# Extra Pool-engine work on a scratch buffer in the three gather layers

A Trainium2 kernel in raw Bass, reviewed for correctness before it was run.

## The reference

~~~python
import numpy as np
import jax
import jax.numpy as jnp
def _softmax(x, axis=-1):
    return jax.nn.softmax(x, axis=axis)
def _gelu(x):
    return jax.nn.gelu(x, approximate=True)
def _silu(x):
    return jax.nn.silu(x)
def _sigmoid(x):
    return jax.nn.sigmoid(x)
def _layernorm(x, axis=-1, eps=1e-05):
    m = jnp.mean(x, axis=axis, keepdims=True)
    v = jnp.var(x, axis=axis, keepdims=True)
    return (x - m) / jnp.sqrt(v + eps)
def _scatter_add(tgt, idx, src, axis=0):
    return tgt.at[idx].add(src)
def _segment_sum(src, seg, n):
    return jax.ops.segment_sum(src, seg, n)
kernel_name = 'mk_gnn_preln_d4_gnn_r8_d707d7'
def setup_inputs(seed: int=0):
    np.random.seed(seed)
    _w = jnp.asarray
    def _rec_inputs():
        import jax
        import jax.numpy as jnp
        _gk = jax.random.key(seed)
        x = -0.000202 + 1 * jax.random.normal(jax.random.fold_in(_gk, 1), (12500, 64), jnp.float32)
        src = jax.random.randint(jax.random.fold_in(_gk, 2), (400000,), 0, 12500, jnp.int32)
        dst = jnp.minimum((12500 * jax.random.uniform(jax.random.fold_in(_gk, 3), (400000,)) ** 2.0).astype(jnp.int32), 99999)
        _o = jnp.argsort(dst, stable=True)
        src = src[_o]
        dst = dst[_o]
        edge_attr_16 = 0.000312547 + 1.00004 * jax.random.normal(jax.random.fold_in(_gk, 12), (400000, 16), jnp.float32)
        edge_attr_64 = -6.74381e-05 + 0.999835 * jax.random.normal(jax.random.fold_in(_gk, 13), (400000, 64), jnp.float32)
        edge_type_16 = jax.random.randint(jax.random.fold_in(_gk, 15), (400000,), 0, 16, jnp.int32)
        edge_weight1 = jax.random.uniform(jax.random.fold_in(_gk, 16), (400000, 1), jnp.float32, 0.0, 1)
        return (x, src, dst, edge_attr_16, edge_attr_64, edge_type_16, edge_weight1)
    x, src, dst, edge_attr_16, edge_attr_64, edge_type_16, edge_weight1 = _rec_inputs()
    def _L0_gnn_setup():
        import jax, jax.numpy as jnp
        import numpy as np
        N_NODES = 12500
        N_EDGES = 400000
        IN_FEAT = 64
        OUT_FEAT = 64
        NUM_RELS = 16
        key = jax.random.key(seed)
        k1, k2, k3, k4, k5, k6 = jax.random.split(key, 6)
        h = jax.random.normal(k1, (N_NODES, IN_FEAT), dtype=jnp.float32)
        weight = jax.random.normal(k2, (NUM_RELS, IN_FEAT, OUT_FEAT), dtype=jnp.float32) * 0.1
        norm = jax.random.uniform(k3, (N_EDGES, 1), dtype=jnp.float32)
        src = jax.random.randint(k4, (N_EDGES,), 0, N_NODES, dtype=jnp.int32)
        dst = jax.random.randint(k5, (N_EDGES,), 0, N_NODES, dtype=jnp.int32)
        rel_type = jax.random.randint(k6, (N_EDGES,), 0, NUM_RELS, dtype=jnp.int32)
        return {'h': h, 'weight': weight, 'norm': norm, 'src': src, 'dst': dst, 'rel_type': rel_type}
    _L0_gnn_all = _L0_gnn_setup()
    _L0_gnn_in = {k: v for k, v in _L0_gnn_all.items() if k in ('weight',)}
    del _L0_gnn_all
    def _L1_gnn_setup():
        import jax, jax.numpy as jnp
        import numpy as np
        N_NODES = 6250
        N_EDGES = 156250
        D_NODE = 64
        D_EDGE = 64
        M_OUT = 64
        U_OUT = 64
        key = jax.random.key(seed)
        k1, k2, k3, k4, k5, k6 = jax.random.split(key, 6)
        H = jax.random.normal(k1, (N_NODES, D_NODE), dtype=jnp.float32)
        Xe = jax.random.normal(k2, (N_EDGES, D_EDGE), dtype=jnp.float32)
        id_Xe = jax.random.randint(k3, (2, N_EDGES), 0, N_NODES, dtype=jnp.int64)
        M_W = jax.random.normal(k4, (M_OUT, D_NODE + D_EDGE), dtype=jnp.float32) * 0.05
        M_b = jnp.zeros((M_OUT,), dtype=jnp.float32)
        U_W = jax.random.normal(k5, (U_OUT, D_NODE + M_OUT), dtype=jnp.float32) * 0.05
        U_b = jnp.zeros((U_OUT,), dtype=jnp.float32)
        return {'H': H, 'Xe': Xe, 'id_Xe': id_Xe, 'M_W': M_W, 'M_b': M_b, 'U_W': U_W, 'U_b': U_b}
    _L1_gnn_all = _L1_gnn_setup()
    _L1_gnn_in = {k: v for k, v in _L1_gnn_all.items() if k in ('M_W', 'M_b', 'U_W', 'U_b')}
    del _L1_gnn_all
    def _L2_gnn_setup():
        import jax, jax.numpy as jnp
        import numpy as np
        N_NODES = 6250
        N_EDGES = 100000
        D_IN = 64
        D_OUT = 64
        NUM_RELS = 16
        key = jax.random.key(seed)
        k1, k2, k3, k4, k5 = jax.random.split(key, 5)
        feat = jax.random.normal(k1, (N_NODES, D_IN), dtype=jnp.float32)
        weight = jax.random.normal(k2, (NUM_RELS, D_IN, D_OUT), dtype=jnp.float32) * 0.05
        src = jax.random.randint(k3, (N_EDGES,), 0, N_NODES, dtype=jnp.int32)
        dst = jax.random.randint(k4, (N_EDGES,), 0, N_NODES, dtype=jnp.int32)
        etypes = jax.random.randint(k5, (N_EDGES,), 0, NUM_RELS, dtype=jnp.int32)
        return {'feat': feat, 'weight': weight, 'src': src, 'dst': dst, 'etypes': etypes}
    _L2_gnn_all = _L2_gnn_setup()
    _L2_gnn_in = {k: v for k, v in _L2_gnn_all.items() if k in ('weight',)}
    del _L2_gnn_all
    def _L3_gnn_setup():
        import jax, jax.numpy as jnp
        import numpy as np
        N_NODES = 12500
        N_EDGES = 125000
        DIM = 64
        EDGE_DIM = 16
        LN_EPS = 1e-05
        key = jax.random.key(seed)
        ks = jax.random.split(key, 12)
        s = 1.0 / np.sqrt(DIM)
        se = 1.0 / np.sqrt(EDGE_DIM)
        return {'x': jax.random.normal(ks[0], (N_NODES, DIM), dtype=jnp.float32), 'edge_index': jax.random.randint(ks[1], (2, N_EDGES), 0, N_NODES, dtype=jnp.int64), 'edge_attr': jax.random.normal(ks[2], (N_EDGES, EDGE_DIM), dtype=jnp.float32), 'eps': jnp.asarray(0.0, dtype=jnp.float32), 'We': jax.random.uniform(ks[3], (EDGE_DIM, DIM), jnp.float32, -se, se), 'be': jax.random.uniform(ks[4], (DIM,), jnp.float32, -se, se), 'W1': jax.random.uniform(ks[5], (DIM, DIM), jnp.float32, -s, s), 'b1': jax.random.uniform(ks[6], (DIM,), jnp.float32, -s, s), 'W2': jax.random.uniform(ks[7], (DIM, DIM), jnp.float32, -s, s), 'b2': jax.random.uniform(ks[8], (DIM,), jnp.float32, -s, s), 'gamma': jnp.ones((DIM,), dtype=jnp.float32), 'beta': jnp.zeros((DIM,), dtype=jnp.float32)}
    _L3_gnn_all = _L3_gnn_setup()
    _L3_gnn_in = {k: v for k, v in _L3_gnn_all.items() if k in ('eps', 'We', 'be', 'W1', 'b1', 'W2', 'b2', 'gamma', 'beta')}
    del _L3_gnn_all
    return {'x': x, 'src': src, 'dst': dst, 'edge_attr_16': edge_attr_16, 'edge_attr_64': edge_attr_64, 'edge_type_16': edge_type_16, 'edge_weight1': edge_weight1, 'L0_gnn_weight': _L0_gnn_in['weight'], 'L1_gnn_M_W': _L1_gnn_in['M_W'], 'L1_gnn_M_b': _L1_gnn_in['M_b'], 'L1_gnn_U_W': _L1_gnn_in['U_W'], 'L1_gnn_U_b': _L1_gnn_in['U_b'], 'L2_gnn_weight': _L2_gnn_in['weight'], 'L3_gnn_eps': _L3_gnn_in['eps'], 'L3_gnn_We': _L3_gnn_in['We'], 'L3_gnn_be': _L3_gnn_in['be'], 'L3_gnn_W1': _L3_gnn_in['W1'], 'L3_gnn_b1': _L3_gnn_in['b1'], 'L3_gnn_W2': _L3_gnn_in['W2'], 'L3_gnn_b2': _L3_gnn_in['b2'], 'L3_gnn_gamma': _L3_gnn_in['gamma'], 'L3_gnn_beta': _L3_gnn_in['beta']}
def reference(x, src, dst, edge_attr_16, edge_attr_64, edge_type_16, edge_weight1, L0_gnn_weight, L1_gnn_M_W, L1_gnn_M_b, L1_gnn_U_W, L1_gnn_U_b, L2_gnn_weight, L3_gnn_eps, L3_gnn_We, L3_gnn_be, L3_gnn_W1, L3_gnn_b1, L3_gnn_W2, L3_gnn_b2, L3_gnn_gamma, L3_gnn_beta):
    import jax
    import jax.numpy as jnp
    def _L0_gnn_ref(h, weight, norm, src, dst, rel_type):
        import jax, jax.numpy as jnp
        import numpy as np
        N_NODES = 12500
        N_EDGES = 400000
        IN_FEAT = 64
        OUT_FEAT = 64
        NUM_RELS = 16
        n_nodes = h.shape[0]
        transformed = jnp.einsum('nd,rdo->nro', h, weight)
        msg = transformed[src, rel_type] * norm
        agg = jax.ops.segment_sum(msg, dst, num_segments=n_nodes)
        return jax.nn.relu(agg)
    def _L1_gnn_ref(H, Xe, id_Xe, M_W, M_b, U_W, U_b):
        import jax, jax.numpy as jnp
        import numpy as np
        N_NODES = 6250
        N_EDGES = 156250
        D_NODE = 64
        D_EDGE = 64
        M_OUT = 64
        U_OUT = 64
        features = H[id_Xe[0]]
        M_in = jnp.concatenate([features, Xe], axis=1)
        Y = jax.nn.relu(M_in @ M_W.T + M_b)
        Z = jax.ops.segment_sum(Y, id_Xe[1], num_segments=H.shape[0])
        U_in = jnp.concatenate([H, Z], axis=1)
        H_next = jax.nn.relu(U_in @ U_W.T + U_b)
        return H_next
    def _L2_gnn_ref(feat, weight, src, dst, etypes):
        import jax, jax.numpy as jnp
        import numpy as np
        N_NODES = 6250
        N_EDGES = 100000
        D_IN = 64
        D_OUT = 64
        NUM_RELS = 16
        num_rels = weight.shape[0]
        h_src = feat[src]
        msg = jnp.zeros((h_src.shape[0], weight.shape[2]), dtype=feat.dtype)
        for r in range(num_rels):
            mask = etypes == r
            msg = msg + h_src * mask[:, None].astype(feat.dtype) @ weight[r]
        out = jax.ops.segment_sum(msg, dst, num_segments=feat.shape[0])
        return out
    def _L3_gnn_ref(x, edge_index, edge_attr, eps, We, be, W1, b1, W2, b2, gamma, beta):
        import jax, jax.numpy as jnp
        import numpy as np
        N_NODES = 12500
        N_EDGES = 125000
        DIM = 64
        EDGE_DIM = 16
        LN_EPS = 1e-05
        i, j = (edge_index[0], edge_index[1])
        msg = x[j] + (edge_attr @ We + be)
        agg = jax.ops.segment_sum(msg, i, num_segments=x.shape[0])
        h = (1.0 + eps) * x + agg
        out = jax.nn.relu(h @ W1 + b1) @ W2 + b2
        mu = jnp.mean(out, axis=-1, keepdims=True)
        var = jnp.var(out, axis=-1, keepdims=True)
        return (out - mu) * jax.lax.rsqrt(var + LN_EPS) * gamma + beta
    edge_index = jnp.stack([src, dst])
    h = jnp.maximum(_layernorm(x, axis=-1), 0.0)
    x = x + _L0_gnn_ref(h, L0_gnn_weight, edge_weight1, src, dst, edge_type_16)
    h = jnp.maximum(_layernorm(x, axis=-1), 0.0)
    x = x + _L1_gnn_ref(h, edge_attr_64, edge_index, L1_gnn_M_W, L1_gnn_M_b, L1_gnn_U_W, L1_gnn_U_b)
    h = jnp.maximum(_layernorm(x, axis=-1), 0.0)
    x = x + _L2_gnn_ref(h, L2_gnn_weight, src, dst, edge_type_16)
    h = jnp.maximum(_layernorm(x, axis=-1), 0.0)
    x = x + _L3_gnn_ref(h, edge_index, edge_attr_16, L3_gnn_eps, L3_gnn_We, L3_gnn_be, L3_gnn_W1, L3_gnn_b1, L3_gnn_W2, L3_gnn_b2, L3_gnn_gamma, L3_gnn_beta)
    return x
_drawn_inputs = setup_inputs
def setup_inputs(seed=0):
    import zlib
    import numpy as np
    out = dict(_drawn_inputs(seed))
    spreads = {'L1_gnn_M_b': (0.0, 0.1),
     'L1_gnn_U_b': (0.0, 0.293),
     'L3_gnn_gamma': (1.0, 0.2),
     'L3_gnn_beta': (0.0, 0.718)}
    factors = {'L3_gnn_b1': 57.222, 'L3_gnn_b2': 26.544, 'edge_attr_16': 2.86, 'L3_gnn_We': 2.903}
    for name, (base, spread) in spreads.items():
        noise = np.random.default_rng([zlib.crc32(name.encode()), seed]).standard_normal(out[name].shape)
        drawn = base * np.exp(spread * noise) if base else spread * noise
        out[name] = jnp.asarray(drawn.astype(out[name].dtype))
    for name, factor in factors.items():
        out[name] = (out[name] * factor).astype(out[name].dtype)
    return out
~~~

## The kernel before

This version passed the check below.

Parts that the change does not touch are left out, as marked.

~~~python
from contextlib import ExitStack
import concourse.bass as bass
from concourse import mybir
F32 = mybir.dt.float32
BF16 = mybir.dt.bfloat16
I32 = mybir.dt.int32
ALU = mybir.AluOpType
ACT = mybir.ActivationFunctionType
AX = mybir.AxisListType
P = 128
N = 12500
E = 400000
D = 64
R = 16
FE = 16
NB = -(-N // P)
COLS = E // P
G = 8
RING = 4
TILES = -(-((E + NB * (P - 1)) // P) // (G * RING)) * G * RING
GROUPS = TILES // G
ITERS = GROUPS // RING
SLOTS = TILES * P
NPAD = NB * P
QT = 4
RING2 = 8
QUADS = -(-((E + NB * (QT * P - 1)) // (QT * P)) // (G // QT * RING2)) * (G // QT * RING2)
GROUPS2 = QUADS * QT // G
SLOTS2 = QUADS * QT * P
EPS = 1e-5
ARENA = 53200
R_GIDX, R_SRC, R_SLOT = 0, 1, 2
R_W, R_DSTL = 3, 4
R_ONE, R_EA, R_SRCL = 5, 6, 22
R_Q = 24
RW = 88
MW = D + 1 + FE
PARTS = 3
ROW = PARTS * MW + 1
SKIP = 1 << 20
CG = 5
SG = 5
SIT = COLS // (CG * SG)
RG = 6
AHEAD = 2
KEYS = 2
EQ = 3 * P
EW = EQ + CG * FE
WIDE = KEYS * NB
DV = 86
SPARE = -(-NB // G)
# ... lines 52 to 58 left out
class Semaphores:
    def __init__(self, nc):
        self.nc, self.taken = nc, []
    def __call__(self, name):
        self.taken.append(self.nc.alloc_semaphore(name=name))
# ... lines 64 to 75 left out
def build(nc, a, out):
    ctx = ExitStack()
    with ctx:
        sem = Semaphores(nc)
        rec = nc.dram_tensor("rec", (SLOTS + SPARE * G * P, RW), F32).ap()
        rec2 = nc.dram_tensor("rec2", (SLOTS2, ROW), BF16).ap()
        table = nc.dram_tensor("table", (NPAD, R * D), F32).ap()
        ptable = nc.dram_tensor("ptable", (NPAD, D), F32).ap()
        arena = ctx.enter_context(nc.sbuf_tensor("arena", [P, ARENA], F32))
# ... lines 85 to 95 left out
        psum = ctx.enter_context(nc.psum_tensor("psum", [P, 4096], F32))
# ... lines 97 to 129 left out
def starts_stage(nc, sem, a, b, psum, iotaf, ident, iotab, identb, ones, pidx, epsc, blkd, blks,
# ... lines 131 to 146 left out
    FULL = E // (G * P)
    FILLS = (GROUPS - FULL) * G + (GROUPS2 - FULL) * (G // QT)
# ... lines 149 to 153 left out
    TC, QC = ([(c, min(512, n - c)) for c in range(0, n, 512)] for n in (TILES, QUADS))
# ... lines 155 to 161 left out
    with nc.Block() as block:
        @block.sync
        def _(sp):
# ... lines 165 to 179 left out
            sp.wait_ge(s_filled, NB * 16)
        @block.gpsimd
        def _(pool):
            nc.gpsimd.iota(iotaf, [[1, P]], base=0, channel_multiplier=0, allow_small_or_imprecise_dtypes=True).then_inc(s_iota, 1)
            nc.gpsimd.iota(pidx, [[0, 1]], base=0, channel_multiplier=1, allow_small_or_imprecise_dtypes=True).then_inc(s_iota, 1)
            nc.gpsimd.iota(nums, [[1, NB + 1]], base=0, channel_multiplier=0, allow_small_or_imprecise_dtypes=True).then_inc(s_iota, 1)
            nc.gpsimd.iota(tio, [[1, TILES]], base=0, channel_multiplier=0, allow_small_or_imprecise_dtypes=True).then_inc(s_iota, 1)
        @block.scalar
        def _(act):
# ... lines 189 to 303 left out
def record_stage(nc, sem, a, b, psum, iotaf, ident, identb, epsc, ints, flts, srcl, keys, off, padq, lasts, x, rec, rec2, table):
# ... lines 305 to 338 left out
    TAKES = 3
    with nc.Block() as block:
# ... lines 341 to 479 left out
        def _(dve):
# ... lines 481 to 500 left out
            ORDERS = 6
# ... lines 502 to 533 left out
                        reduce(m, g)
                    if g == 1 and block:
                        dve.wait_ge(s_ht, i)
                        wait_earlier(dve, s_tm, i - 1)
                        v.tensor_copy(ht[0:D, :], ps_h).then_inc(s_hc, 1)
                    if g == 3 and block:
                        dve.wait_ge(s_tm, i)
                        wait_earlier(dve, s_out, (i - 1) * 16)
                        v.tensor_copy(tb[:, half:], ps_w[:, half:]).then_inc(s_tv, 1)
                if ranks:
                    order(i + 1)
            link(v.tensor_copy(nums, iotaf[:, 0:NB]))
            one_hots(0, 0)
            v.memset(wx2, 0.0).then_inc(s_z, 1)
            for g in range(SG):
                take(g, g, 0)
                one_hots(g + 1, (g + 1) % SG)
                take(g, g, 1)
                take(g, g, 2)
                reduce(g, g)
            order(0)
            for g in range(SG):
                last = v.memset(recs[g], 1.0)
            last.then_inc(s_const, 1)
            v.memset(x, 0.0).then_inc(s_z, 1)
            dve.wait_ge(s_const, 1)
            dve.wait_ge(s_w, 16 * (2 + CG))
            step(0, block=False)
            dve.wait_ge(s_x, 32)
            layer_norm(nc, dve, link, s_sum, s_std, 1, x, h, sq, small, True)
            step(1)
            with dve.Fori(2, NB + 1) as i:
                step(i)
            with dve.Fori(NB + 1, SIT - 2) as i:
                step(i, block=False)
            step(SIT - 2, block=False, ahead=False)
            step(SIT - 1, block=False, ranks=False)
        @block.gpsimd
        def _(pool):
            def step(i):
                for g in range(SG):
                    pool.wait_ge(s_av[g], i + 1)
                    pool.wait_ge(s_qv[g], i + 1)
                    pool.sem_inc(s_begun)
                    for j in range(CG):
                        nc.gpsimd.indirect_dma_start(rec, bass.IndirectOffsetOnAxis(ap=stage[g][:, j:j + 1], axis=0),
                                                     recs[g][:, j * RW:(j + 1) * RW], None).then_inc(s_sc[g], 16)
            peeled(pool, SIT, step)
            for g in range(SG):
                pool.wait_ge(s_sc[g], SIT * 16 * CG)
            pool.wait_ge(s_out, NB * 16)
LN_LINKS = 6
def layer_norm(nc, dve, link, s_sum, s_std, n, src, xc, sq, small, relu, blocks=NB):
    v = nc.vector
    s3 = src.rearrange("p (b f) -> p b f", f=D)
    c3, q3 = xc.rearrange("p (b f) -> p b f", f=D), sq.rearrange("p (b f) -> p b f", f=D)
    mean, var, rs = small
    wide = lambda t: t.rearrange("p (b o) -> p b o", o=1).to_broadcast([P, NB, D])
    link(v.tensor_reduce(mean, s3, AX.X, ALU.add))
    link(v.tensor_scalar(mean, mean, 1.0 / D, None, ALU.mult))
    link(v.tensor_tensor(c3, s3, wide(mean), ALU.subtract))
    link(v.tensor_tensor(sq, xc, xc, ALU.mult))
    v.tensor_reduce(var, q3, AX.X, ALU.add).then_inc(s_sum, 1)
    dve.wait_ge(s_std, n)
    link(v.reciprocal(rs, rs))
    if relu:
        link(v.scalar_tensor_tensor(c3, c3, 0.0, wide(rs), ALU.max, ALU.mult))
    else:
        link(v.tensor_tensor(c3, c3, wide(rs), ALU.mult))
def tables_stage(nc, sem, a, name, b, psum, identb, epsc, x, acc, h, how, weight, dest, hparts):
    width = weight.shape[1] if weight is not None else 0
    sq = b.take(NB * D)
    small = [b.take(NB) for _ in range(3)]
    w, wrest = (b.take(width) for _ in range(2))
    wparts = [b.take(width // 2, BF16) for _ in range(PARTS)]
    wmixed = b.take(width // 2, BF16)
    hb, ht = ([b.take(P, BF16) for _ in range(2)] for _ in range(2))
    tb = [b.take(width) for _ in range(2)]
    s_v, s_sum, s_std, s_h, s_w, s_wp = (sem(f"{name}_{n}") for n in ("v", "sum", "std", "h", "w", "wp"))
    s_hb, s_t, s_tc, s_mm, s_ca, s_cv, s_out = ([sem(f"{name}_{n}{k}") for k in range(2)] for n in ("hb", "t", "tc", "mm", "ca", "cv", "out"))
    s_begun = sem(f"{name}_begun")
    ps_t = [psum[:, 512 * k:512 * k + 2 * P] for k in range(2)]
    ps_m = [psum[:, 1024 + 1024 * k:1024 + 1024 * k + width] for k in range(2)]
    half = min(512, width)
    last_pair = NB // 2 - 1
    with nc.Block() as block:
        @block.sync
        def _(sp):
            if width:
                sp.dma_start(w[0:D, :], weight).then_inc(s_w, 16)
                sp.dma_start(w[D:P, :], weight).then_inc(s_w, 16)
                def step(i):
                    for k in range(2):
                        sp.wait_ge(s_ca[k], i + 1)
                        if width > 512:
                            sp.wait_ge(s_cv[k], i + 1)
                        sp.dma_start(dest[bass.ds(i * (2 * P) + k * P, P), :], tb[k]).then_inc(s_out[k], 16)
                peeled(sp, NB // 2, step)
                for k in range(2):
                    sp.wait_ge(s_out[k], 16 * (NB // 2))
        @block.gpsimd
        def _(pool):
            if width:
                pool.wait_ge(s_h, 1)
                def step(i):
                    for k in range(2):
                        wait_earlier(pool, s_t[k], i)
                        pool.sem_inc(s_begun)
                        at = i * (2 * PARTS * D) + k * PARTS * D
                        nc.gpsimd.tensor_copy(hb[k][:, 0:PARTS * D], hparts[:, bass.ds(at, PARTS * D)])
                        nc.gpsimd.tensor_copy(hb[k][:, PARTS * D:2 * P], hparts[:, bass.ds(at + 2 * D, D)]).then_inc(s_hb[k], 1)
                peeled(pool, NB // 2, step)
        @block.scalar
        def _(act):
            act.wait_ge(s_sum, 1)
            nc.scalar.activation(small[2], small[1], ACT.Sqrt, bias=epsc, scale=1.0 / D).then_inc(s_std, 1)
            if width:
                def step(i):
                    for k in range(2):
                        act.wait_ge(s_mm[k], i + 1)
                        wait_earlier(act, s_out[k], i * 16)
                        nc.scalar.copy(tb[k][:, 0:half], ps_m[k][:, 0:half]).then_inc(s_ca[k], 1)
                peeled(act, NB // 2, step)
        @block.tensor
        def _(pe):
            def turn(i, k):
                pe.wait_ge(s_hb[k], i + 1)
                wait_earlier(pe, s_tc[k], i)
                nc.tensor.matmul(ps_t[k][:, 0:P], hb[k][:, 0:P], identb, start=True, stop=True)
                nc.tensor.matmul(ps_t[k][:, P:2 * P], hb[k][:, P:2 * P], identb, start=True, stop=True).then_inc(s_t[k], 1)
            def products(i, k):
                pe.wait_ge(s_tc[k], i + 1)
                wait_earlier(pe, s_ca[k], i)
                if width > 512:
                    wait_earlier(pe, s_cv[k], i)
                pairs = [(ht[k][:, 0:P], part) for part in wparts] + [(ht[k][:, P:2 * P], wmixed), (ht[k][0:D, P:2 * P], wparts[2][0:D, :])]
                for n, (left, right) in enumerate(pairs):
                    for c in range(0, width, half):
                        last = nc.tensor.matmul(ps_m[k][:, c:c + half], left, right[:, c:c + half], start=n == 0, stop=n == len(pairs) - 1)
                last.then_inc(s_mm[k], 1)
            if width:
                pe.wait_ge(s_wp, 2)
                def step(i, more=True):
                    turn(i, 1)
                    products(i, 0)
                    if more:
                        turn(i + 1, 0)
                    products(i, 1)
                turn(0, 0)
                peeled(pe, last_pair, step)
                step(last_pair, False)
        @block.vector
        def _(dve):
            v = nc.vector
            chain = [0]
            def link(ins):
                chain[0] += 1
                ins.then_inc(s_v, 1)
                dve.wait_ge(s_v, chain[0])
            if width:
                dve.wait_ge(s_w, 32)
                link(v.tensor_copy(wparts[0], w))
                link(v.tensor_tensor(wrest, w, wparts[0], ALU.subtract))
                link(v.tensor_copy(wparts[1], wrest))
                link(v.tensor_tensor(wparts[2], wrest, wparts[1], ALU.subtract))
                v.tensor_copy(wmixed[0:D, :], wparts[0][0:D, :]).then_inc(s_wp, 1)
                v.tensor_copy(wmixed[D:P, :], wparts[1][D:P, :]).then_inc(s_wp, 1)
            if how == "relu":
                link(v.scalar_tensor_tensor(x, acc, 0.0, x, ALU.max, ALU.add))
            elif how == "add":
                link(v.tensor_tensor(x, x, acc, ALU.add))
            layer_norm(nc, dve, link, s_sum, s_std, 1, x, h, sq, small, True)
            h3, rest = h.rearrange("p (b f) -> p b f", f=D), sq.rearrange("p (b f) -> p b f", f=D)
            p4 = hparts.rearrange("p (b k f) -> p b k f", k=PARTS, f=D)
            link(v.tensor_copy(p4[:, :, 0, :], h3))
            link(v.tensor_tensor(rest, h3, p4[:, :, 0, :], ALU.subtract))
            link(v.tensor_copy(p4[:, :, 1, :], rest))
            link(v.tensor_tensor(p4[:, :, 2, :], rest, p4[:, :, 1, :], ALU.subtract))
            v.sem_inc(s_h)
            def copy_turned(i, k):
                dve.wait_ge(s_t[k], i + 1)
                wait_earlier(dve, s_mm[k], i)
                v.tensor_copy(ht[k], ps_t[k]).then_inc(s_tc[k], 1)
            def copy_product(i, k):
                if width > 512:
                    dve.wait_ge(s_mm[k], i + 1)
                    wait_earlier(dve, s_out[k], i * 16)
                    v.tensor_copy(tb[k][:, half:width], ps_m[k][:, half:width]).then_inc(s_cv[k], 1)
            if width:
                def step(i, more=True):
                    copy_turned(i, 1)
                    copy_product(i, 0)
                    if more:
                        copy_turned(i + 1, 0)
                    copy_product(i, 1)
                copy_turned(0, 0)
                peeled(dve, last_pair, step)
                step(last_pair, False)
def gather_layer(nc, sem, name, b, psum, iotaf, blkd, acc, rec, table, field, weighted, relu_q):
    recs, rows, hot = ([b.take(G * n) for _ in range(RG)] for n in (RW, D, P))
    s_ld, s_g, s_hot, s_mm, s_sum, s_msg = ([sem(f"{name}_{n}{q}") for q in range(RG)] for n in ("ld", "g", "hot", "mm", "sum", "msg"))
    s_add = [sem(f"{name}_add{j}") for j in range(G)]
    s_zero, s_begun = sem(f"{name}_zero"), sem(f"{name}_begun")
    recg = rec.rearrange("(g p j) w -> g p (j w)", p=P, j=G)
    tab = table if table.shape[1] == D else table.rearrange("n (r f) -> (n r) f", f=D)
    ps = [psum[:, 512 * q:512 * (q + 1)] for q in range(RG)]
    TURNS, REST = GROUPS // RG, GROUPS % RG
    with nc.Block() as block:
        @block.sync
        def _(sp):
            def step(i, groups=RG):
                for q in range(groups):
                    wait_earlier(sp, s_g[q], i * (16 * G))
                    wait_earlier(sp, s_hot[q], i)
                    if relu_q:
                        wait_earlier(sp, s_sum[q], i)
                    sp.dma_start(recs[q], recg[bass.ds(i * RG + q, 1)].rearrange("o p w -> (o p) w")).then_inc(s_ld[q], 16)
            peeled(sp, TURNS, step)
            step(TURNS, REST)
        @block.gpsimd
        def _(pool):
            def step(i, groups=RG):
                for q in range(groups):
                    idx = recs[q].bitcast(I32).rearrange("p (j w) -> p j w", w=RW)
                    pool.wait_ge(s_ld[q], i * 16 + 16)
                    wait_earlier(pool, s_mm[q], i)
                    pool.sem_inc(s_begun)
                    for j in range(G):
                        nc.gpsimd.indirect_dma_start(rows[q][:, j * D:(j + 1) * D], None, tab,
                                                     bass.IndirectOffsetOnAxis(ap=idx[:, j, field:field + 1], axis=0)).then_inc(s_g[q], 16)
            peeled(pool, TURNS, step)
            step(TURNS, REST)
        @block.vector
        def _(dve):
            v = nc.vector
            regs = [dve.alloc_register(f"{name}_at{j}") for j in range(G)]
            v.memset(acc, 0.0).then_inc(s_zero, 1)
            dve.wait_ge(s_zero, 1)
            def one_hots(i, q):
                r = recs[q].rearrange("p (j w) -> p j w", w=RW)
                dve.wait_ge(s_ld[q], i * 16 + 16)
                wait_earlier(dve, s_mm[q], i)
                for j in range(G):
                    last = v.tensor_scalar(hot[q][:, j * P:(j + 1) * P], iotaf, r[:, j, R_DSTL:R_DSTL + 1],
                                           r[:, j, R_W:R_W + 1] if weighted else None,
                                           ALU.is_equal, *([ALU.mult] if weighted else []))
                last.then_inc(s_hot[q], 1)
            def add_group(i, q):
                dve.load(regs, blkd[0:1, bass.ds(i * (RG * G) + q * G, G)])
                ats = [dve.snap(reg, min_val=0, max_val=(NB - 1) * D) for reg in regs]
                dve.wait_ge(s_mm[q], i + 1)
                n = i * RG + q
                if not isinstance(n, int):
                    n = dve.snap(n, min_val=1, max_val=GROUPS)
                for j in range(G):
                    block_sum = acc[:, bass.ds(ats[j], D)]
                    if j == 0:
                        wait_earlier(dve, s_add[G - 1], n)
                    elif j == 1:
                        n1 = n + 1
                        if not isinstance(n1, int):
                            n1 = dve.snap(n1, min_val=1, max_val=GROUPS)
                        dve.wait_ge(s_add[0], n1)
                    else:
                        dve.wait_ge(s_add[j - 1], n1)
                    v.tensor_tensor(block_sum, block_sum, ps[q][:, j * D:(j + 1) * D], ALU.add).then_inc(s_add[j], 1)
            def add_terms(i, q):
                r = recs[q].rearrange("p (j w) -> p j w", w=RW)
                mine = rows[q].rearrange("p (j f) -> p j f", f=D)
                dve.wait_ge(s_g[q], i * (16 * G) + 16 * G)
                v.tensor_tensor(mine, mine, r[:, :, R_Q:RW], ALU.add).then_inc(s_sum[q], 1)
            def step(i, groups=RG, ahead=True):
                for q in range(groups):
                    if ahead:
                        one_hots(i + (q + AHEAD) // RG, (q + AHEAD) % RG)
                    if relu_q:
                        add_terms(i, q)
                    if q:
                        add_group(i, q - 1)
                    elif not isinstance(i, int) or i:
                        add_group(i - 1, RG - 1)
            for q in range(AHEAD):
                one_hots(0, q)
            peeled(dve, TURNS, step)
            step(TURNS, REST, ahead=False)
            add_group(TURNS, REST - 1)
        @block.scalar
        def _(act):
            if relu_q:
                def step(i, groups=RG):
                    for q in range(groups):
                        act.wait_ge(s_sum[q], i + 1)
                        nc.scalar.activation(rows[q], rows[q], ACT.Relu).then_inc(s_msg[q], 1)
                peeled(act, TURNS, step)
                step(TURNS, REST)
        @block.tensor
        def _(pe):
            def step(i, groups=RG):
                for q in range(groups):
                    pe.wait_ge(s_hot[q], i + 1)
                    if relu_q:
                        pe.wait_ge(s_msg[q], i + 1)
                    else:
                        pe.wait_ge(s_g[q], i * (16 * G) + 16 * G)
                    wait_earlier(pe, s_add[G - 1], (i - 1) * RG + (q + 1))
                    for j in range(G):
                        last = nc.tensor.matmul(ps[q][:, j * D:(j + 1) * D], hot[q][:, j * P:(j + 1) * P],
                                                rows[q][:, j * D:(j + 1) * D], start=True, stop=True)
                    last.then_inc(s_mm[q], 1)
            peeled(pe, TURNS, step)
            step(TURNS, REST)
def update_stage(nc, sem, a, b, psum, ident, x, acc, h):
    uw, ub = b.take(D), b.take(D)
    cat, ct = ([b.take(P) for _ in range(2)] for _ in range(2))
    pos = [b.take(D) for _ in range(2)]
    s_w, s_cat, s_t, s_ct, s_mm, s_b, s_x = (sem(f"u_{n}") for n in ("w", "cat", "t", "ct", "mm", "b", "x"))
    ps_t = [psum[:, 512 * k:512 * k + P] for k in range(2)]
    ps_m = [psum[:, 1024 + 512 * k:1024 + 512 * k + D] for k in range(2)]
    with nc.Block() as block:
        @block.sync
        def _(sp):
            sp.dma_start(uw, a["uw"]).then_inc(s_w, 16)
            sp.dma_start(ub, a["ub"].to_broadcast([P, D])).then_inc(s_w, 16)
        @block.scalar
        def _(act):
            def step(i):
                for k in range(2):
                    wait_earlier(act, s_t, i * 2 + k)
                    nc.scalar.copy(cat[k][:, 0:D], h[:, bass.ds(i * (2 * D) + k * D, D)])
                    nc.scalar.copy(cat[k][:, D:P], acc[:, bass.ds(i * (2 * D) + k * D, D)]).then_inc(s_cat, 1)
                    act.wait_ge(s_t, i * 2 + (k + 1))
                    wait_earlier(act, s_mm, i * 2 + k)
                    nc.scalar.copy(ct[k], ps_t[k]).then_inc(s_ct, 1)
            peeled(act, NB // 2, step)
        @block.tensor
        def _(pe):
            pe.wait_ge(s_w, 32)
            def step(i):
                for k in range(2):
                    pe.wait_ge(s_cat, i * 2 + (k + 1))
                    nc.tensor.transpose(ps_t[k], cat[k], ident).then_inc(s_t, 1)
                    pe.wait_ge(s_ct, i * 2 + (k + 1))
                    wait_earlier(pe, s_b, i * 2 + k)
                    nc.tensor.matmul(ps_m[k], ct[k], uw, start=True, stop=True).then_inc(s_mm, 1)
            peeled(pe, NB // 2, step)
        @block.vector
        def _(dve):
            v = nc.vector
            dve.wait_ge(s_w, 32)
            def step(i):
                for k in range(2):
                    xb = x[:, bass.ds(i * (2 * D) + k * D, D)]
                    dve.wait_ge(s_mm, i * 2 + (k + 1))
                    wait_earlier(dve, s_x, i * 2 + k)
                    v.tensor_tensor(pos[k], ps_m[k], ub, ALU.add).then_inc(s_b, 1)
                    dve.wait_ge(s_b, i * 2 + (k + 1))
                    v.scalar_tensor_tensor(xb, pos[k], 0.0, xb, ALU.max, ALU.add).then_inc(s_x, 1)
            peeled(dve, NB // 2, step)
def scatter_messages(nc, sem, b, psum, iotab, identb, blkd, hparts, rec, rec2):
    recs = [b.take(G * RW) for _ in range(RING)]
    rows, hot = ([b.take(G * n // 2, BF16) for _ in range(RING)] for n in (ROW, P))
    HW = PARTS * D
    hb, hot_t = ([b.take(G * n // 2, BF16) for _ in range(2)] for n in (HW, P))
    rest = b.take(G * (1 + FE))
    slots = [b.take(G, I32) for _ in range(RING)]
    s_e = sem("m_e")
    s_ld, s_sc, s_hot, s_hb, s_t, s_tc, s_mm, s_r, s_f = (
        [sem(f"m_{n}{q}") for q in range(RING)] for n in ("ld", "sc", "hot", "hb", "t", "tc", "mm", "r", "f"))
    s_begun = sem("m_begun")
    recg = rec.rearrange("(g p j) w -> g p (j w)", p=P, j=G)
    ps_t = [psum[:, 512 * k:512 * (k + 1)].bitcast(BF16) for k in range(2)]
    ps_m = [psum[:, 1024 + 512 * k:1024 + 512 * k + 2 * HW] for k in range(G // 2)]
    def parts(q):
        return rows[q].rearrange("p (j w) -> p j w", w=ROW)[:, :, 0:PARTS * MW].rearrange("p j (k w) -> p j k w", w=MW)
    with nc.Block() as block:
        @block.sync
        def _(sp):
            def step(i):
                for q in range(RING):
                    wait_earlier(sp, s_hot[q], i)
                    wait_earlier(sp, s_f[q], i)
                    wait_earlier(sp, s_r[q], i)
                    sp.dma_start(recs[q], recg[bass.ds(i * RING + q, 1)].rearrange("o p w -> (o p) w")).then_inc(s_ld[q], 16)
            peeled(sp, ITERS, step)
        @block.gpsimd
        def _(pool):
            def step(i):
                for q in range(RING):
                    pool.wait_ge(s_r[q], i + 1)
                    pool.wait_ge(s_f[q], i + 1)
                    pool.sem_inc(s_begun)
                    for j in range(G):
                        nc.gpsimd.indirect_dma_start(rec2, bass.IndirectOffsetOnAxis(ap=slots[q][:, j:j + 1], axis=0),
                                                     rows[q][:, j * ROW:(j + 1) * ROW], None,
                                                     bounds_check=SLOTS2 - 1, oob_is_err=False).then_inc(s_sc[q], 16)
            peeled(pool, ITERS, step)
            for q in range(RING):
                pool.wait_ge(s_sc[q], ITERS * 16 * G)
        @block.vector
        def _(dve):
            v = nc.vector
            def take_group(i, q):
                dve.wait_ge(s_mm[q], i + 1)
                wait_earlier(dve, s_sc[q], i * (16 * G))
                for k in range(G // 2):
                    v.tensor_copy(parts(q)[:, 2 * k:2 * k + 2, :, 0:D],
                                  ps_m[k].rearrange("p (j k f) -> p j k f", k=PARTS, f=D))
                r = recs[q].bitcast(I32).rearrange("p (j w) -> p j w", w=RW)
                v.tensor_copy(slots[q].rearrange("p (j o) -> p j o", o=1), r[:, :, R_SLOT:R_SLOT + 1]).then_inc(s_r[q], 1)
            def step(i):
                for q in range(RING):
                    r = recs[q].rearrange("p (j w) -> p j w", w=RW)
                    dve.wait_ge(s_ld[q], i * 16 + 16)
                    wait_earlier(dve, s_t[q], i)
                    for j in range(G):
                        last = v.tensor_scalar(hot[q][:, j * P:(j + 1) * P], iotab, r[:, j, R_DSTL:R_DSTL + 1], None, ALU.is_equal)
                    last.then_inc(s_hot[q], 1)
                    wait_earlier(dve, s_sc[q], i * (16 * G))
                    e, left = r[:, :, R_ONE:R_ONE + 1 + FE], rest.rearrange("p (j f) -> p j f", f=1 + FE)
                    part = [parts(q)[:, :, k, D:MW] for k in range(PARTS)]
                    wait_earlier(dve, s_e, i * (4 * RING) + 4 * q)
                    v.tensor_copy(part[0], e).then_inc(s_e, 1)
                    dve.wait_ge(s_e, i * (4 * RING) + (4 * q + 1))
                    v.tensor_tensor(left, e, part[0], ALU.subtract).then_inc(s_e, 1)
                    dve.wait_ge(s_e, i * (4 * RING) + (4 * q + 2))
                    v.tensor_copy(part[1], left).then_inc(s_e, 1)
                    dve.wait_ge(s_e, i * (4 * RING) + (4 * q + 3))
                    v.tensor_tensor(part[2], left, part[1], ALU.subtract).then_inc(s_e, 1)
# ... lines 962 to 1002 left out
def source_sums(nc, sem, b, psum, iotab, blks, acc2, rec2):
# ... lines 1004 to 1008 left out
    GQ = G // QT
# ... lines 1010 to 1068 left out
def last_stage(nc, sem, a, b, psum, ident, epsc, x, acc, h, acc2, out):
# ... lines 1070 to 1072 left out
    BL = 7
# ... lines 1074 to 1178 left out
def kernel(x, src, dst, edge_attr_16, edge_attr_64, edge_type_16, edge_weight1, L0_gnn_weight, L1_gnn_M_W,
# ... lines 1180 to 1207 left out
    for name, value in arrays.items():
        value = np.ascontiguousarray(value)
        in_map["in_" + name] = value
        aps[name] = nc.dram_tensor("in_" + name, value.shape, mybir.dt.from_np(value.dtype), kind="ExternalInput").ap()
    result = nc.dram_tensor("result", (N, D), F32, kind="ExternalOutput").ap()
# ... lines 1213 to 1216 left out
~~~

## The change

Each gather layer takes a further 1024-word scratch area from the arena. Before the Pool engine issues a group's eight indirect gathers, it clears that scratch area with one memset. The change puts a fixed amount of engine work on the Pool queue per group, so that its cost beside descriptor generation and VectorE can be seen. The data path of the layer stays as it was.

~~~diff
--- before.py
+++ after.py
@@ -730,8 +730,9 @@
                 peeled(dve, last_pair, step)
                 step(last_pair, False)
 def gather_layer(nc, sem, name, b, psum, iotaf, blkd, acc, rec, table, field, weighted, relu_q):
     recs, rows, hot = ([b.take(G * n) for _ in range(RG)] for n in (RW, D, P))
+    spare = b.take(2 * 512)
     s_ld, s_g, s_hot, s_mm, s_sum, s_msg = ([sem(f"{name}_{n}{q}") for q in range(RG)] for n in ("ld", "g", "hot", "mm", "sum", "msg"))
     s_add = [sem(f"{name}_add{j}") for j in range(G)]
     s_zero, s_begun = sem(f"{name}_zero"), sem(f"{name}_begun")
     recg = rec.rearrange("(g p j) w -> g p (j w)", p=P, j=G)
@@ -757,8 +758,9 @@
                     idx = recs[q].bitcast(I32).rearrange("p (j w) -> p j w", w=RW)
                     pool.wait_ge(s_ld[q], i * 16 + 16)
                     wait_earlier(pool, s_mm[q], i)
                     pool.sem_inc(s_begun)
+                    nc.gpsimd.memset(spare, 0.0)
                     for j in range(G):
                         nc.gpsimd.indirect_dma_start(rows[q][:, j * D:(j + 1) * D], None, tab,
                                                      bass.IndirectOffsetOnAxis(ap=idx[:, j, field:field + 1], axis=0)).then_inc(s_g[q], 16)
             peeled(pool, TURNS, step)
~~~

## The check

The check is the build for the chip, then a run in the instruction-level simulator with its race detector on. The run must end, and the outputs must be finite and agree with the reference within bounds. The ways it can end:

A. it passes
B. a data race: two accesses to the same memory (SBUF, PSUM or DRAM) that nothing orders, a PSUM bank conflict among them
C. a semaphore race: a wait that different increments can meet, or an increment or clear that is not ordered with a wait and can change what the wait sees
D. deadlock or hang: instructions wait on each other for ever, whether the build finds the cycle, the simulator stops, or the run times out
E. NaN or inf turns up in an output or on the way
F. wrong values: finite, but they differ from the reference by more than the check allows
G. a read of memory that was never written or still holds another tile's data, or an access out of bounds
H. the build refuses the kernel: no space, an operand or instruction that the hardware rules do not allow, or a check of the builder such as low-precision accumulation
I. the chip stops the program with an error

## The review, before the run

The change touches one new buffer, `spare`, and one new instruction, `nc.gpsimd.memset(spare, 0.0)`. With `GROUPS` = 404 and `RG` = 6, `TURNS` is 67 and `REST` is 2. The memset therefore runs 404 times per layer.

**Same-engine write after write on `spare`.** This is the place that deserves the least trust. Every group writes the same 1024 words, and the memset has no `then_inc`. Between the memsets of groups n and n+1, Pool waits on `s_ld[q]` and on `s_mm[q]` of the previous trip. Neither shows that memset n has completed, so only Pool's program order separates the two writes.

On the chip this is harmless. The Trainium skill's GPSIMD Engine Reference gives each Q7 core its own 16 partitions, taken instruction by instruction. Its stale-read warning concerns partitions that a different core wrote. Here the same core writes the same partitions, always with zero, and nothing reads them.

The doubt is whether the race detector accepts program order for such a pair. The file guards same-engine reuse on VectorE carefully: `link`, the `s_e` chain, and `wait_earlier(dve, s_x, i * 2 + k)` before `pos[k]` is rewritten. The first two guard reads of fresh results. The `s_x` wait guards only a rewrite, and may be mere caution. No visible non-PE pair settles the question. A strict detector would report B at the second memset.

**Space.** The layer took 6·8·(88+64+128) = 13440 words and now takes 14464. The visible long-lived buffers come to about 32,850 words:
- `x`, `acc` and `h` at 6272 each.
- `hparts` at 9408, if it stays resident during the gathers.
- `blkd` at 3232 and `blks` at 880.
- About 500 words of constants.

With the layer that makes about 47,300 of `ARENA` = 53200. If `acc2` (about 98·81 = 7938 words) had its own place beside all of these, the old version would already have overflowed, so something is overlaid. The allocator is not shown, so H keeps a small chance.

**Overlap with other buffers.** `spare` is taken after `recs`, `rows` and `hot`, so none of them moves. Nothing in the layer aliases it unless the allocator does.

**Stage boundary.** The last memset has no semaphore. The old code already leaves the final `acc` additions of `add_group` to the end of the block, and the next stage reads `acc` without a wait. Block exit therefore orders engine work. DMA completions get explicit waits at stage ends.

**Semaphores.** No increment or wait is added. Per full turn, `s_g[q]` still gets 8·16 = 128, matching `i * (16 * G) + 16 * G`. `s_ld`, `s_hot`, `s_mm` and `s_add` are unchanged. No semaphore race appears.

**Deadlock.** The memset waits on nothing, and Pool reaches it only after the waits it already had. The gathers are delayed but still issued. Contention with VectorE on the shared SBUF port pair blocks one instruction for a while, not for ever.

**Gather order.** The indirect gathers follow the memset on the same queue and still come after `pool.wait_ge(s_ld[q], i * 16 + 16)` and the `s_mm[q]` wait. The index read and the reuse of `rows[q]` stay protected.

**Operand rules.** The output is a dense fp32 [128, 1024] SBUF slice at a static address. Pool may write SBUF, and PSUM is not involved.

**Uninitialised reads, bounds and numerics.** `spare` is never read. The gather indices, the PE products and the accumulation are untouched, so neither NaN nor a changed value has a source.

What remains is the detector's view of two Pool writes in program order, and the unseen arena margin. The two writes come from one in-order engine to the same partitions, which is the benign form of reuse.

Chances: A 57%, B 32%, C 1%, D 1%, E 0%, F 1%, G 1%, H 7%, I 0%.

Forecast: A

## The result

The version failed with a data race.

~~~text
RaceCondition: Single-core race (core 0)
WRITE(arena) without proper synchronization with prior op WRITE(arena) which is Pool instruction #3135, but this WRITE is only synchronized with Pool instructions through #3134.
Prior Instruction I-2724 :  PL Memset out=[dt.float32@arena_set+40018:[[53200, 128], [1, 1024]]] mode=Const constant=0 
Current Instruction I-2751 :  PL Memset out=[dt.float32@arena_set+40018:[[53200, 128], [1, 1024]]] mode=Const constant=0 
~~~

## The repair

A later version passed the same check. Against the failing version:

~~~diff
--- before.py
+++ after.py
@@ -725,19 +725,21 @@
                     copy_product(i, 0)
                     if more:
                         copy_turned(i + 1, 0)
                     copy_product(i, 1)
                 copy_turned(0, 0)
                 peeled(dve, last_pair, step)
                 step(last_pair, False)
 def gather_layer(nc, sem, name, b, psum, iotaf, blkd, acc, rec, table, field, weighted, relu_q):
     recs, rows, hot = ([b.take(G * n) for _ in range(RG)] for n in (RW, D, P))
-    spare = b.take(2 * 512)
+    spare = [b.take(G * P) for _ in range(RG)]
+    assert b.at <= ARENA - NB * D
+    s_pause = [sem(f"{name}_pause{q}") for q in range(RG)]
     s_ld, s_g, s_hot, s_mm, s_sum, s_msg = ([sem(f"{name}_{n}{q}") for q in range(RG)] for n in ("ld", "g", "hot", "mm", "sum", "msg"))
     s_add = [sem(f"{name}_add{j}") for j in range(G)]
     s_zero, s_begun = sem(f"{name}_zero"), sem(f"{name}_begun")
     recg = rec.rearrange("(g p j) w -> g p (j w)", p=P, j=G)
     tab = table if table.shape[1] == D else table.rearrange("n (r f) -> (n r) f", f=D)
     ps = [psum[:, 512 * q:512 * (q + 1)] for q in range(RG)]
     TURNS, REST = GROUPS // RG, GROUPS % RG
     with nc.Block() as block:
         @block.sync
@@ -752,20 +754,21 @@
             peeled(sp, TURNS, step)
             step(TURNS, REST)
         @block.gpsimd
         def _(pool):
             def step(i, groups=RG):
                 for q in range(groups):
                     idx = recs[q].bitcast(I32).rearrange("p (j w) -> p j w", w=RW)
                     pool.wait_ge(s_ld[q], i * 16 + 16)
                     wait_earlier(pool, s_mm[q], i)
+                    wait_earlier(pool, s_pause[q], i)
                     pool.sem_inc(s_begun)
-                    nc.gpsimd.memset(spare, 0.0)
+                    nc.gpsimd.memset(spare[q], 0.0).then_inc(s_pause[q], 1)
                     for j in range(G):
                         nc.gpsimd.indirect_dma_start(rows[q][:, j * D:(j + 1) * D], None, tab,
                                                      bass.IndirectOffsetOnAxis(ap=idx[:, j, field:field + 1], axis=0)).then_inc(s_g[q], 16)
             peeled(pool, TURNS, step)
             step(TURNS, REST)
         @block.vector
         def _(dve):
             v = nc.vector
             regs = [dve.alloc_register(f"{name}_at{j}") for j in range(G)]
~~~

## Why

The fault is one buffer rewritten for every group by an instruction whose completion nothing records. `spare = b.take(2 * 512)` gives the layer a single scratch area. Pool runs `nc.gpsimd.memset(spare, 0.0)` once per group, with no `then_inc` and no wait on the memset before it.

The message shows this directly. The prior and current instructions are both `PL Memset`, both at `arena_set+40018`, both `[1, 1024]`. The tool counts Pool as known complete through #3134, while the earlier memset is #3135. It falls just outside what the later one is synchronized with.

The waits already in the step do not reach it. Take consecutive groups n and n+1. Before group n+1's memset, Pool waits on `s_ld[q]` and on `wait_earlier(pool, s_mm[q], i)`:
- `s_mm[q]` counts matmuls of the same `q` one trip earlier. With `RG` = 6 that is group n-5.
- `s_ld[q]` comes from a load that SP issues after `wait_earlier(sp, s_g[q], i * (16 * G))`, which also concerns group n-5.

Neither depends on group n's memset. In trip 0 there is no earlier group for them to refer to. Pool's own program order is all that separates the two writes, and the detector does not accept that for this pair.

The repair has two working parts:
- `nc.gpsimd.memset(spare[q], 0.0).then_inc(s_pause[q], 1)` records completion. `wait_earlier(pool, s_pause[q], i)` makes the next write of that buffer wait for it. Each `q` gets one increment per trip, so trip i waits for the i already made. `GROUPS` = 404 gives 67 full trips and a rest of 2, so the last waits are for 67 on `q` = 0 and 1, and 67 trips supply them.
- `spare = [b.take(G * P) for _ in range(RG)]` gives each `q` its own 1024 words. Neighbouring groups no longer overlap, and the wait concerns a memset six groups back.

Together they give a real order between any two writes of the same bytes. They do not hide the accesses from the detector. Six buffers alone would leave the same `q` rewritten each trip without a wait on its memset's own completion; the `s_mm[q]` wait there reaches only gathers issued after that memset. One buffer with a wait on the preceding memset's increment should also order the writes. Neither variant was run.

`assert b.at <= ARENA - NB * D` has nothing to do with the race. It guards space now that the scratch takes 6144 words. The layer that raised the message starts its scratch at 40018. If that start holds in the repair, the scratch ends at 46162, under the limit 53200 - 6272 = 46928.

Some points stay open. The bodies of `peeled` and `wait_earlier` are left out above, so the two instruction ids are not tied to particular trips. The layer that raised the message is not named, and which instruction #3134 is remains unknown.

## On a chip

Harm on a chip is unlikely: both writes put zero in the same words, nothing reads them, and each Q7 core handles its own 16 partitions and starts the next Pool instruction only after finishing its share of the last. This rests on the code and on the Trainium skill's GPSIMD Engine Reference, not on a chip run, so for this pair the objection is the checker's.

## The review in hindsight

The review named the exact pair and the exact cause ("A strict detector would report B at the second memset"), then forecast A with B at 32%. It went wrong in closing the doubt: "the benign form of reuse". That settles harm on the chip, while the check asks whether a wait orders the two writes.

It also misread part of the evidence from the version that passed. Of `link` and the `s_e` chain it says "The first two guard reads of fresh results". In `scatter_messages`, `rest` is one scratch buffer rewritten for every group. The fourth operation carries `then_inc(s_e, 1)` and the next group waits for that count, though VectorE does not read `part[2]` again in the lines shown. That guards reuse on the same engine.

The `s_x` wait before `pos[k]` is rewritten is another such guard, dismissed as possibly "mere caution". On Pool itself, `hb[k]` in `tables_stage` is rewritten only after `wait_earlier(pool, s_t[k], i)`, whose chain runs back through `s_hb[k]`. Each of these scratch rewrites sits behind a wait, and the new memset would have been the exception. That did not prove the rule, but it pointed to B.

The checks of semaphore counts, gather order and boundaries found no fault, and the run showed none there.

## What to carry to other kernels

When an instruction outside the PE is added that writes a scratch buffer on every trip, find the wait or explicit drain that covers its own previous write, even on the same engine, with the same value and no reader. The run above shows the race detector rejecting two Pool writes separated only by program order. Count how many groups back each existing wait reaches; here the waits tied to a ring slot reached a whole ring back, not the group before. Judge harm on the chip and acceptance by the checker as two separate questions.
